# A change to a kernel

A Trainium2 kernel in Tile for eight cores. Each change is traced through the code before it is run; then its result is given, and at the end why.

## The inputs

From the reference program:

~~~python
kernel_name = 'mk_conv_seq_d2_conv_nchw64_120fea'
~~~

The reference program's inputs, by name, type and shape, before any split over the cores:

~~~text
x: bfloat16 [16, 64, 128, 128]
L0_conv_bias: bfloat16 [1, 64, 1, 1]
L0_conv_up_filter: bfloat16 [12, 12]
L0_conv_dn_filter: bfloat16 [12, 12]
L1_conv_ln1_w: bfloat16 [1, 64, 1, 1]
L1_conv_ln1_b: bfloat16 [1, 64, 1, 1]
L1_conv_pw1_w: bfloat16 [128, 64]
L1_conv_pw1_b: bfloat16 [128]
L1_conv_dw_w: bfloat16 [128, 1, 3, 3]
L1_conv_dw_b: bfloat16 [128]
L1_conv_sca_w: bfloat16 [64, 64]
L1_conv_sca_b: bfloat16 [64]
L1_conv_pw2_w: bfloat16 [64, 64]
L1_conv_pw2_b: bfloat16 [64]
L1_conv_ln2_w: bfloat16 [1, 64, 1, 1]
L1_conv_ln2_b: bfloat16 [1, 64, 1, 1]
L1_conv_pw3_w: bfloat16 [128, 64]
L1_conv_pw3_b: bfloat16 [128]
L1_conv_pw4_w: bfloat16 [64, 64]
L1_conv_pw4_b: bfloat16 [64]
L1_conv_beta1: bfloat16 [1, 64, 1, 1]
L1_conv_beta2: bfloat16 [1, 64, 1, 1]
~~~

## The kernel

This version passes the check below. Lines that stand in the diff are not repeated here, as marked.

~~~python
import numpy as np
import ml_dtypes
import concourse.bass as bass
from concourse import mybir
from concourse.libnrt import PhysicalAddress, get_dma_mask_from_physical
from concourse.replica_groups import logical_to_physical_core_id
BF = mybir.dt.bfloat16
F32 = mybir.dt.float32
F16 = mybir.dt.float16
ACT = mybir.ActivationFunctionType
ALU = mybir.AluOpType
AX = mybir.AxisListType
SLOPE = 0.2
GAIN = float(np.float32(np.sqrt(2.0)))
# ... lines 15 to 36 stand in the diff
        b = hh * 64
        indc[b + 0] = [1, 0, 1, 0]
        indc[b + 1] = [0, 1, 0, 1]
# ... lines 40 to 51 stand in the diff
        pool = lambda name, bufs: es.enter_context(tc.sbuf_pool(name=name, bufs=bufs))
        cst = pool("cst", 1)
# ... lines 54 to 61 stand in the diff
        sm = pool("sm", 2)
        psp = es.enter_context(tc.psum_pool(name="psp", bufs=4))
        es.enter_context(tc.manual_schedule(engines={mybir.EngineType.PE}))
        def ps():
            return psp.tile([128, 1024], F32, name="pst")
        busy = {"A": 0.0, "V": 0.0}
        def spend(e, n):
            busy[e] += n * (0.83 if e == "A" else 1.04) + 60
        def pick(n):
            e = "A" if busy["A"] + n * 0.83 <= busy["V"] + n * 1.04 else "V"
            spend(e, n)
            return e
        def copy(dst, src, n):
            if pick(n) == "A":
                nc.scalar.activation(dst, src, ACT.Copy)
            else:
                nc.vector.tensor_copy(dst, src)
        def relu(dst, src, n):
            if pick(n) == "A":
# ... lines 81 to 92 stand in the diff
                    c0 = ch * XC + o
                    nc.sync.dma_start(t[:, o:o + n], x[s, c0:c0 + n].rearrange("c h w -> h c w"))
                    nc.gpsimd.tensor_tensor(out=t[:, o:o + n], in0=t[:, o:o + n],
                                            in1=biasb[:, c0:c0 + n, None].to_broadcast([128, n, 128]), op=ALU.add)
                res.append(t)
            return res
        def bcast(name, n, key, eng=nc.scalar):
            t = cst.tile([128, n], BF, name=name)
            eng.dma_start(t[:], bass.AP(ins[key], 0, [[0, 128], [1, n]]))
            return t
        def const(name, arr, dt, eng=nc.scalar):
            d = nc.inline_tensor(arr, name=name + "_d")
            t = cst.tile(list(arr.shape), dt, name=name)
            eng.dma_start(t[:], d[:])
# ... lines 107 to 113 stand in the diff
        def factors(f, name, scale_u, scale_v):
            f3 = f[:].rearrange("p (a b) -> p a b", a=12)
            u = cst.tile([128, 14], F32, name=name + "u")
            v = cst.tile([128, 14], F32, name=name + "v")
            nc.gpsimd.memset(u[:], 0.0)
            nc.gpsimd.memset(v[:], 0.0)
            nc.vector.tensor_reduce(out=u[:, 1:13], in_=f3, axis=AX.X, op=ALU.add)
            s = cst.tile([128, 1], F32, name=name + "s")
            def rest():
                nc.vector.tensor_reduce(out=v[:, 1:13], in_=f3.rearrange("p a b -> p b a"), axis=AX.X, op=ALU.add)
                nc.vector.tensor_reduce(out=s[:], in_=u[:, 1:13], axis=AX.X, op=ALU.add)
                nc.vector.reciprocal(s[:], s[:])
                nc.vector.tensor_scalar(out=v[:], in0=v[:], scalar1=s[:], scalar2=scale_v, op0=ALU.mult, op1=ALU.mult)
                if scale_u != 1.0:
                    nc.vector.tensor_scalar(out=u[:], in0=u[:], scalar1=scale_u, scalar2=None, op0=ALU.mult)
            return u, v, rest
        def up_band(u, name):
            e0 = cst.tile([128, 7], F32, name=name + "e0")
            e1 = cst.tile([128, 6], F32, name=name + "e1")
            nc.vector.tensor_tensor(out=e0[:], in0=u[:, 0:13:2], in1=u[:, 1:14:2], op=ALU.add)
            nc.vector.tensor_tensor(out=e1[:], in0=u[:, 1:12:2], in1=u[:, 2:13:2], op=ALU.add)
            t = cst.tile([128, 256], BF, name=name)
            tv = t[:].rearrange("p (r a) -> p r a", a=2)
            for a, e, d0 in ((0, e0, 0), (1, e1, 1)):
                for k in range(7 - d0):
                    m = Z[:, ZB + d0 + k - 3:ZB + d0 + k - 3 + 128]
                    if k == 0:
                        nc.vector.tensor_scalar(out=tv[:, :, a], in0=m, scalar1=e[:, 0:1], scalar2=None, op0=ALU.mult)
                    else:
                        nc.vector.scalar_tensor_tensor(out=tv[:, :, a], in0=m, scalar=e[:, k:k + 1], in1=tv[:, :, a],
                                                       op0=ALU.mult, op1=ALU.add)
            return t
        def dn_band(u, name, eng=nc.vector):
            e = cst.tile([128, 13], F32, name=name + "e")
            eng.tensor_tensor(out=e[:], in0=u[:, 0:13], in1=u[:, 1:14], op=ALU.add)
            t = cst.tile([128, 70], BF, name=name)
            for k in range(13):
                c = ZB - 6 + k - 5
                m = Z[:, c:c + 139:2]
                if k == 0:
                    eng.tensor_scalar(out=t[:], in0=m, scalar1=e[:, 0:1], scalar2=None, op0=ALU.mult)
                else:
                    eng.scalar_tensor_tensor(out=t[:], in0=m, scalar=e[:, k:k + 1], in1=t[:], op0=ALU.mult, op1=ALU.add)
            return t
        def composite(A, D, scale, name):
            at = cst.tile([128, 256], BF, name=name + "at")
            pt = ps()
            for hi in range(2):
                nc.tensor.matmul(pt[:, hi * 128:(hi + 1) * 128], lhsT=A[:, hi * 128:(hi + 1) * 128], rhs=identb, start=True, stop=True)
            nc.scalar.activation(at[:], pt[:, 0:256], ACT.Copy)
            nc.tensor.matmul(pt[:, 512:579], lhsT=at[:, 0:128], rhs=D[:, 3:70], start=True, stop=False, skip_group_check=True)
            nc.tensor.matmul(pt[:, 573:640], lhsT=at[:, 128:256], rhs=D[:, 0:67], start=False, stop=True, skip_group_check=True)
            t = cst.tile([128, 128], BF, name=name)
            nc.scalar.activation(t[:], pt[:, 512:640], ACT.Copy, scale=scale)
            return t
        uu, uv, rest_u = factors(fu, "fu", 1.0, 1.0)
        Au = up_band(uu, "Au")
        rest_u()
        Av = up_band(uv, "Av")
        du, dv, rest_d = factors(fd, "fd", 0.5 * GAIN * (1.0 - SLOPE), 0.5)
        rest_d()
        Du = dn_band(du, "Du")
        Dv = dn_band(dv, "Dv")
        busy["V"] += 11000
        M = {}
        dwb = bcast("dwb", 1152, "L1_conv_dw_w", nc.sync)
        b1b = bcast("b1b", 128, "L1_conv_pw1_b", nc.sync)
# ... lines 181 to 187 stand in the diff
        keys64 = ["L1_conv_ln1_w", "L1_conv_ln1_b", "L1_conv_ln2_w", "L1_conv_ln2_b", "L1_conv_sca_b",
                  "L1_conv_pw2_b", "L1_conv_pw4_b", "L1_conv_beta1", "L1_conv_beta2"]
        for i, k in enumerate(keys64):
            for hh in range(2):
                nc.sync.dma_start(vecs[hh * 64:hh * 64 + 64, i:i + 1], bass.AP(ins[k], 0, [[1, 64], [1, 1]]))
        for j, k in enumerate(["L1_conv_dw_b", "L1_conv_pw3_b", "L1_conv_pw1_b"]):
            for hh in range(2):
                nc.sync.dma_start(vecs[hh * 64:hh * 64 + 64, 9 + 2 * j:11 + 2 * j], bass.AP(ins[k], 0, [[1, 64], [64, 2]]))
        dwp = cst.tile([128, 2, 9], BF, name="dwp")
        for hh in range(2):
            nc.sync.dma_start(dwp[hh * 64:hh * 64 + 64], bass.AP(ins["L1_conv_dw_w"], 0, [[9, 64], [576, 2], [1, 9]]))
        raws = {}
        for key, rows in (("pw1", 128), ("pw3", 128), ("pw2", 64), ("pw4", 64), ("sca", 64)):
            raw = cst.tile([rows, 2, 64], BF, name=key + "r")
            nc.sync.dma_start(raw[:], bass.AP(ins[f"L1_conv_{key}_w"], 0, [[64, rows], [0, 2], [1, 64]]))
# ... lines 203 to 212 stand in the diff
            nc.gpsimd.tensor_copy(vec[:, 0:15], vecs[:, 0:15])
            P["ln1w"], P["ln1b"], P["ln2w"], P["ln2b"], P["scab"], pw2b, pw4b, bt1, bt2 = [vec[:, i:i + 1] for i in range(9)]
            P["dwbias"], P["pw3b"], P["pw1b"] = vec[:, 9:11], vec[:, 11:13], vec[:, 13:15]
            dwsum = cst.tile([128, 2], F32, name="dwsum")
            nc.vector.tensor_reduce(out=dwsum[:], in_=dwp[:], axis=AX.X, op=ALU.add)
            P["dwsum"] = dwsum
            def wT(pt, o, key, rows):
                raw = raws[key]
                nc.tensor.matmul(pt[:, o:o + rows], lhsT=raw[:].rearrange("p a b -> p (a b)"), rhs=Z[0:rows, ZB:ZB + rows],
                                 start=True, stop=True)
            pt = ps()
            for o, key, rows in ((0, "pw1", 128), (128, "pw3", 128), (256, "pw2", 64), (320, "pw4", 64), (384, "sca", 64)):
                wT(pt, o, key, rows)
            wt = cst.tile([128, 448], F32, name="wt")
            nc.vector.tensor_copy(wt[:], pt[:, 0:448])
            w1T, w3T, w2T, w4T, scaT = wt[:, 0:128], wt[:, 128:256], wt[:, 256:320], wt[:, 320:384], wt[:, 384:448]
            P["w3T"] = w3T
            def dup(t, q, name, scale):
                d = cst.tile([128, 2, 64], F32, name=name)
                nc.gpsimd.tensor_scalar(out=d[:], in0=t[:, None, q * 64:q * 64 + 64].to_broadcast([128, 2, 64]), scalar1=scale,
                                        scalar2=None, op0=ALU.mult)
                return d
            P["w1d"] = [dup(w1T, q, f"w1d{q}", 0.5) for q in range(2)]
            P["w3d"] = [dup(w3T, q, f"w3d{q}", 0.5) for q in range(2)]
            P["scad"] = dup(scaT, 0, "scad", 1.0 / HW)
            Wb = cst.tile([128, 9, 128], F32, name="Wb")
            nc.gpsimd.tensor_tensor(out=Wb[:], in0=dwb[:].rearrange("p (o t) -> p t o", t=9),
                                    in1=w1T[:, None, :].to_broadcast([128, 9, 128]), op=ALU.mult)
            P["Wb"] = Wb
            tmp = cst.tile([128, 128, 9], F32, name="cftmp")
            nc.gpsimd.tensor_tensor(out=tmp[:], in0=dwb[:].rearrange("p (o t) -> p o t", t=9),
                                    in1=cmask[:, None, :].to_broadcast([128, 128, 9]), op=ALU.mult)
            CF = cst.tile([128, 128], F32, name="CF")
            nc.vector.tensor_reduce(out=CF[:], in_=tmp[:], axis=AX.X, op=ALU.add)
            P["CF"] = CF
            w2b = cst.tile([128, 64], F32, name="w2b")
            nc.gpsimd.tensor_tensor(out=w2b[:], in0=w2T, in1=beta1b[:], op=ALU.mult)
            w4b = cst.tile([128, 64], F16, name="w4b")
            nc.gpsimd.tensor_tensor(out=w4b[:], in0=w4T, in1=beta2b[:], op=ALU.mult)
            bias2 = cst.tile([128, 1], F32, name="bias2")
            nc.gpsimd.tensor_tensor(out=bias2[:], in0=pw2b, in1=bt1, op=ALU.mult)
# ... lines 254 to 261 stand in the diff
                for k in range(4):
                    nc.tensor.matmul(pt[:, k * 256:(k + 1) * 256], lhsT=xb[:, (g % 4) * 4 + k, :], rhs=Au[:], start=True, stop=True)
                t = s1p.tile([128, 4, 256], BF, name="s1t")
                copy(t[:].rearrange("p a b -> p (a b)"), pt[:], 1024)
                S1[g] = t
            def s2(g):
                t = S1.pop(g)
                Y[g] = []
                for k2 in range(2):
                    pt = ps()
                    for k in range(2):
                        for hi in range(2):
                            o = (k * 2 + hi) * 256
                            nc.tensor.matmul(pt[:, o:o + 256], lhsT=t[:, k2 * 2 + k, hi * 128:(hi + 1) * 128], rhs=Av[:], start=True, stop=True)
                    y = yp.tile([128, 2, 2, 256], BF, name="yt")
                    relu(y[:].rearrange("p a b c -> p (a b c)"), pt[:], 1024)
                    Y[g].append(y)
            def s3(g):
                ys = Y.pop(g)
                c0 = g * 4
                pt = ps()
                for k in range(4):
                    y = ys[k // 2]
                    for wj in range(2):
                        o = (wj * 4 + k) * 128
                        nc.tensor.matmul(pt[:, o:o + 67], lhsT=y[:, k % 2, 0, wj * 128:(wj + 1) * 128], rhs=Du[:, 3:70],
# ... lines 288 to 331 stand in the diff
                    else:
                        nc.vector.tensor_scalar(out=xi, in0=pt[:], scalar1=1.0, scalar2=None, op0=ALU.mult, op1=ALU.add,
                                                accum_out=st[:, 0, g:g + 1])
                    if pick(1100) == "A":
                        nc.scalar.activation(junk[:], xi, ACT.Square, accum_out=st[:, 1, g:g + 1])
                    else:
# ... lines 338 to 350 stand in the diff
            nc.vector.scalar_tensor_tensor(out=ve[:], in0=tot[:, 0:1], scalar=nm[:], in1=tot[:, 1:2], op0=ALU.mult, op1=ALU.add)
            nc.vector.tensor_scalar(out=ve[:], in0=ve[:], scalar1=0.0, scalar2=EPS, op0=ALU.max, op1=ALU.add)
            rs = sm.tile([128, 1], F32, name="rs")
            nc.gpsimd.tensor_tensor(out=rs[:], in0=ve[:], in1=mhalf[:], op=ALU.pow)
            return nm, rs
        def affine(nm, rs, w, b):
            sc = sm.tile([128, 1], F32, name="sc")
            nc.vector.tensor_tensor(out=sc[:], in0=rs[:], in1=w, op=ALU.mult)
            t = sm.tile([128, 1], F32, name="tt")
# ... lines 360 to 370 stand in the diff
            t1r = sm.tile([128, 128], F32, name="t1r")
            nc.vector.tensor_copy(t1r[:], t1[:].to_broadcast([128, 128]))
            yield
            pt = ps()
            for q in range(2):
                nc.tensor.matmul(pt[:, q:q + 1], lhsT=P["w1d"][q][:].rearrange("p a b -> p (a b)"), rhs=t1[:], start=True, stop=True)
            for q in range(2):
                nc.tensor.matmul(pt[:, 512 + q * 64:512 + q * 64 + 64], lhsT=t1r[:], rhs=P["w1d"][q][:, 0, :], start=True, stop=True)
            cr = sm.tile([128, 128], F32, name="cr")
            nc.vector.tensor_tensor(out=cr[:], in0=pt[:, 512:640], in1=b1b[:], op=ALU.add)
            CW = sm.tile([128, 128], F16, name="CW")
            nc.vector.tensor_tensor(out=CW[:], in0=cr[:], in1=P["CF"][:], op=ALU.mult)
            biasg = sm.tile([128, 2], F32, name="biasg")
            nc.vector.tensor_tensor(out=biasg[:], in0=pt[:, 0:2], in1=P["pw1b"], op=ALU.add)
# ... lines 385 to 396 stand in the diff
                        wo, wi, n = (0, 0, 128) if dx == 0 else ((1, 0, 127) if dx < 0 else (0, 1, 127))
                        for hh in range(2):
                            for j in range(2):
# ... lines 400 to 406 stand in the diff
                            cw = CW[hh * 64:hh * 64 + 64, q * 64:q * 64 + 64]
# ... lines 408 to 414 stand in the diff
                                                 start=False, stop=True, skip_group_check=True)
                ta = wk.tile([128, 2, 256], BF, name="ta")
                p2 = pt[:].rearrange("p (h q n) -> p h q n", h=2, q=2)
                nc.scalar.activation(ta[:], p2[:, :, 0, :], ACT.Identity, bias=biasg[:, 0:1])
                nc.vector.scalar_tensor_tensor(out=g[:, t], in0=p2[:, :, 1, :], scalar=biasg[:, 1:2], in1=ta[:],
                                               op0=ALU.add, op1=ALU.mult, accum_out=gacc[:, t:t + 1])
                spend("A", 512)
                spend("V", 512)
# ... lines 423 to 456 stand in the diff
                    nc.vector.scalar_tensor_tensor(out=junk[:, 0:512], in0=xr, scalar=1.0, in1=xr, op0=ALU.mult, op1=ALU.mult,
                                                   accum_out=acc[:, 1, k:k + 1])
                else:
                    nc.vector.scalar_tensor_tensor(out=xr, in0=p, scalar=P["bias2"][:], in1=xr, op0=ALU.add, op1=ALU.add,
                                                   accum_out=acc[:, 0, k:k + 1])
# ... lines 462 to 474 stand in the diff
            yield
            pt = ps()
            for q in range(2):
                nc.tensor.matmul(pt[:, q:q + 1], lhsT=P["w3d"][q][:].rearrange("p a b -> p (a b)"), rhs=t2[:], start=True, stop=True)
# ... lines 479 to 499 stand in the diff
                    rows = [4 * t + 2 * (tt - t), 4 * t + 4 + 2 * (tt - t)]
                    for q in range(2):
                        for hh in range(2):
                            for j in range(2):
                                o = hh * 512 + q * 256
                                nc.tensor.matmul(pt[j * 64:j * 64 + 64, o:o + 256], lhsT=W3[hh * 64:hh * 64 + 64, q * 64:q * 64 + 64],
                                                 rhs=X2[hh * 64:hh * 64 + 64, rows[j] * 128:rows[j] * 128 + 256],
                                                 start=True, stop=True, skip_group_check=True)
                    p2 = pt[:].rearrange("p (h q n) -> p h q n", h=2, q=2)
                    ta = wk.tile([128, 2, 256], BF, name="ta")
                    nc.scalar.activation(ta[:], p2[:, :, 0, :], ACT.Identity, bias=b3[:, 0:1])
                    g2 = wk.tile([128, 2, 256], BF, name="g2")
                    nc.vector.scalar_tensor_tensor(out=g2[:], in0=p2[:, :, 1, :], scalar=b3[:, 1:2], in1=ta[:], op0=ALU.add, op1=ALU.mult)
                    spend("A", 512)
                    spend("V", 512)
                    gts.append(g2)
                if prev is not None:
                    finish()
                prev = (t, gts)
# ... lines 519 to 600 stand in the diff
~~~

## The check

Each version is built for the chip and then run in the instruction-level simulator with its race detector on. The run must end, and the outputs must be finite and agree with the reference within bounds. A version can fail by a data race, a semaphore race, a deadlock, NaN or inf, wrong values, a read of memory that it has not written, or a refusal by the build. The simulator fills memory that was never written with NaN and refuses most reads of bytes that still belong to an earlier tile. Tile gives a tile its slot at its first write; tiles of one tag take their slots in the order in which the code first writes them, while other ready work may be reordered; a deadlock over slots is found when the kernel is built.

## Change 1, to the kernel above

~~~diff
--- before.py
+++ after.py
@@ -15,22 +15,24 @@
 EPS = 1e-6
 HW = 128 * 128
 def input_shard_spec():
-    return {"x": (("core_a", "core_b", "hbm"), None, None, None)}
+    return {"x": (("core_a", "core_b"), "hbm", None, None), "L0_conv_bias": (None, "hbm", None, None)}
 ZB = 12
 def _consts():
     bf = ml_dtypes.bfloat16
     z = (np.arange(152)[None, :] == np.arange(128)[:, None] + ZB).astype(bf)
     pair = (np.arange(128)[:, None] % 64 == np.arange(128)[None, :] % 64).astype(np.float32)
-    cmask = np.zeros((128, 9), np.float32)
+    pair4 = (np.arange(128)[:, None] % 32 == np.arange(128)[None, :] % 32).astype(np.float32)
+    cmask = np.zeros((8, 128, 9), np.float32)
     for hh in range(2):
         b = hh * 64
         row = 0 if hh == 0 else 2
         for d in range(3):
-            cmask[b + 0, d * 3 + 0] = -1
-            cmask[b + 1, d * 3 + 2] = -1
-            cmask[b + 2, row * 3 + d] = -1
-        cmask[b + 3, row * 3 + 0] = 1
-        cmask[b + 4, row * 3 + 2] = 1
+            cmask[:, b + 0, d * 3 + 0] = -1
+            cmask[:, b + 1, d * 3 + 2] = -1
+            cmask[hh::2, b + 2, row * 3 + d] = -1
+        cmask[hh::2, b + 3, row * 3 + 0] = 1
+        cmask[hh::2, b + 4, row * 3 + 2] = 1
+    cmask = cmask.reshape(1024, 9)
     indc = np.zeros((128, 4), np.float32)
     indr = np.zeros((128, 128), np.float32)
     for hh in range(2):
@@ -40,12 +42,12 @@
         indr[b + 2] = 1
         indr[b + 3, 0] = 1
         indr[b + 4, 127] = 1
-    return z, pair, cmask, indc.astype(bf), indr.astype(bf)
+    return z, pair, pair4, cmask, indc.astype(bf), indr.astype(bf)
 def kernel(tc, ins, outs):
     nc = tc.nc
     out = outs[0]
     x = ins["x"]
-    z_c, pair_c, cmask_c, indc_c, indr_c = _consts()
+    z_c, pair_c, pair4_c, cmask_c, indc_c, indr_c = _consts()
     from contextlib import ExitStack
     es = ExitStack()
     with es:
@@ -54,8 +56,9 @@
         xin = pool("xin", 4)
         s1p = pool("s1p", 4)
         yp = pool("yp", 6)
-        big = pool("big", 1)
-        xpp = pool("xpp", 2)
+        big = pool("big", 2)
+        xpp = pool("xpp", 1)
+        xsp = pool("xsp", 2)
         gp = pool("gp", 2)
         wk = pool("wk", 4)
         jk = pool("jk", 2)
@@ -81,12 +84,13 @@
                 nc.scalar.activation(dst, src, ACT.Relu)
             else:
                 nc.vector.tensor_scalar(out=dst, in0=src, scalar1=0.0, scalar2=None, op0=ALU.max)
-        NCH = 4
-        land = [nc.dram_tensor(f"land{s}", [NCH, 8, 128, 2048], BF) for s in range(2)]
+        NS, NCH = 4, 2
+        RW = 34 * 128
+        land = nc.dram_tensor("land", [NS, NCH, 8, 128, 2048], BF)
         XC = 16
         def load_x(s):
             res = []
-            for ch in range(64 // XC):
+            for ch in range(32 // XC):
                 t = xin.tile([128, XC, 128], BF, name="xch")
                 n = 4 if s == 0 and ch == 0 else XC
                 for o in range(0, XC, n):
@@ -107,7 +111,7 @@
             return t
         fu = bcast("fu", 144, "L0_conv_up_filter")
         Z = const("Z", z_c, BF)
-        biasb = bcast("biasb", 64, "L0_conv_bias")
+        biasb = bcast("biasb", 32, "L0_conv_bias")
         fd = bcast("fd", 144, "L0_conv_dn_filter")
         identb = Z[:, ZB:ZB + 128]
         xsA = load_x(0)
@@ -181,7 +185,11 @@
         beta1b = bcast("beta1b", 64, "L1_conv_beta1", nc.sync)
         beta2b = bcast("beta2b", 64, "L1_conv_beta2", nc.sync)
         pair = const("pair", pair_c, F32, nc.sync)
-        cmask = const("cmask", cmask_c, F32, nc.sync)
+        pair4 = const("pair4", pair4_c, F32, nc.sync)
+        cm_d = nc.inline_tensor(cmask_c, name="cmask_d")
+        cmask = cst.tile([128, 9], F32, name="cmask")
+        pid = nc.sync.partition_id()
+        nc.sync.dma_start(cmask[:], cm_d[bass.ds(pid * 128, 128), :])
         indc = const("indc", indc_c, BF, nc.sync)
         indr = const("indr", indr_c, BF, nc.sync)
         vecs = cst.tile([128, 16], BF, name="vecs")
@@ -203,10 +211,6 @@
             raws[key] = raw
         mhalf = cst.tile([128, 1], F32, name="mhalf")
         nc.gpsimd.memset(mhalf[:], -0.5)
-        T3 = big.tile([128, 3, 66, 2, 64], BF, name="T3")
-        for wj in range(3):
-            nc.gpsimd.memset(T3[:, wj, 0, 0, :], 0.0)
-            nc.gpsimd.memset(T3[:, wj, 65, 1, :], 0.0)
         P = {}
         def prep():
             vec = cst.tile([128, 16], F32, name="vec")
@@ -254,8 +258,11 @@
             bias4 = cst.tile([128, 1], F32, name="bias4")
             nc.gpsimd.tensor_tensor(out=bias4[:], in0=pw4b, in1=bt2, op=ALU.mult)
             P["w2b"], P["w4b"], P["bias2"], P["bias4"] = w2b, w4b, bias2, bias4
-        def l0(s, xs):
+        def l0(s, xs, T3):
             S1, Y = {}, {}
+            for wj in range(3):
+                nc.gpsimd.memset(T3[:, wj, 0, 0, :], 0.0)
+                nc.gpsimd.memset(T3[:, wj, 33, 3, :], 0.0)
             def s1(g):
                 xb = xs[g // 4]
                 pt = ps()
@@ -288,44 +295,46 @@
                                          start=True, stop=False, skip_group_check=True)
                         nc.tensor.matmul(pt[:, o + 61:o + 128], lhsT=y[:, k % 2, 1, wj * 128:(wj + 1) * 128], rhs=Du[:, 0:67],
                                          start=False, stop=True, skip_group_check=True)
-                src = pt[:].rearrange("p (w c h e) -> p w h e c", c=4, w=2, h=2)
+                src = pt[:].rearrange("p (w c b e) -> p w b e c", c=4, w=2, b=4)
                 for wj in range(2):
-                    copy(T3[:, wj, 1:65, :, c0:c0 + 4].rearrange("p e h c -> p h e c"), src[:, wj], 512)
+                    copy(T3[:, wj, 1:33, :, c0:c0 + 4].rearrange("p e b c -> p b e c"), src[:, wj], 512)
             def p3(g):
                 c0 = g * 8
                 pt = ps()
                 for k in range(8):
                     nc.tensor.matmul(pt[:, k * 128:(k + 1) * 128], lhsT=xs[c0 // 16][:, (c0 + k) % 16, :], rhs=M["u"][:], start=True, stop=True)
-                copy(T3[:, 2, 1:65, :, c0:c0 + 8].rearrange("p e h c -> p h e c"),
-                     pt[:].rearrange("p (c h e) -> p h e c", c=8, h=2), 1024)
-            for g in range(18):
-                if g < 16:
+                copy(T3[:, 2, 1:33, :, c0:c0 + 8].rearrange("p e b c -> p b e c"),
+                     pt[:].rearrange("p (c b e) -> p b e c", c=8, b=4), 1024)
+            for g in range(10):
+                if g < 8:
                     s1(g)
                 if s == 0 and g == 2:
                     M["u"] = composite(Au, Du, SLOPE / (1.0 - SLOPE), "Mu")
                     M["v"] = composite(Av, Dv, 1.0, "Mv")
-                if 0 <= g - 1 < 16:
+                if 0 <= g - 1 < 8:
                     s2(g - 1)
                 if g >= 2:
                     s3(g - 2)
                     if g % 2 == 1:
                         p3((g - 3) // 2)
                 yield
-        def step4(XP, st):
+        def step4(s, T3, XS):
+            xr = XS[:, 0:RW].rearrange("p (e w) -> p e w", w=128)
+            st = sm.tile([128, 2, 4], F32, name="bst")
             for wj in range(3):
-                nc.gpsimd.tensor_copy(T3[:, wj, 0, 1, :], T3[:, wj, 64, 0, :])
-                nc.gpsimd.tensor_copy(T3[:, wj, 65, 0, :], T3[:, wj, 1, 1, :])
-            for g in range(9):
+                nc.gpsimd.tensor_copy(T3[:, wj, 0, 1:4, :], T3[:, wj, 32, 0:3, :])
+                nc.gpsimd.tensor_copy(T3[:, wj, 33, 0:3, :], T3[:, wj, 1, 1:4, :])
+            for gi, g in enumerate((0, 1, 4, 2, 3)):
                 pt = ps()
-                rows = range(1 + 8 * g, 9 + 8 * g) if g < 8 else (0, 65)
+                rows = range(1 + 8 * g, 9 + 8 * g) if g < 4 else (0, 33)
                 for k, rr in enumerate(rows):
                     o = k * 128
-                    lhs = [T3[:, wj, rr].rearrange("p h c -> p (h c)") for wj in range(3)]
+                    lhs = [T3[:, wj, rr].rearrange("p b c -> p (b c)") for wj in range(3)]
                     nc.tensor.matmul(pt[:, o:o + 128], lhsT=lhs[2], rhs=M["v"][:], start=True, stop=False, skip_group_check=True)
                     nc.tensor.matmul(pt[:, o:o + 67], lhsT=lhs[0], rhs=Dv[:, 3:70], start=False, stop=False, skip_group_check=True)
                     nc.tensor.matmul(pt[:, o + 61:o + 128], lhsT=lhs[1], rhs=Dv[:, 0:67], start=False, stop=True, skip_group_check=True)
-                if g < 8:
-                    xi = XP[:, 1 + 8 * g:9 + 8 * g, :].rearrange("p a b -> p (a b)")
+                if g < 4:
+                    xi = xr[:, 1 + 8 * g:9 + 8 * g, :].rearrange("p a b -> p (a b)")
                     junk = jk.tile([128, 1024], BF, name="junk")
                     if pick(1100) == "A":
                         nc.scalar.activation(xi, pt[:], ACT.Copy, accum_out=st[:, 0, g:g + 1])
@@ -338,13 +347,19 @@
                         nc.vector.scalar_tensor_tensor(out=junk[:], in0=xi, scalar=1.0, in1=xi, op0=ALU.mult, op1=ALU.mult,
                                                        accum_out=st[:, 1, g:g + 1])
                 else:
-                    copy(XP[:, 0:66:65, :], pt[:, 0:256].rearrange("p (a b) -> p a b", a=2), 256)
+                    copy(xr[:, 0:34:33, :], pt[:, 0:256].rearrange("p (a b) -> p a b", a=2), 256)
+                if gi == 2:
+                    exchange(s, XS, 0)
                 yield
-        def rstd(me, scale):
+            mv = sm.tile([128, 2], F32, name="mv")
+            nc.vector.tensor_reduce(out=mv[:], in_=st[:], axis=AX.X, op=ALU.add)
+            yield
             pt = ps()
-            nc.tensor.matmul(pt[:, 0:2], lhsT=pair[:], rhs=me[:], start=True, stop=True)
-            tot = sm.tile([128, 2], F32, name="tot")
-            nc.vector.tensor_scalar(out=tot[:], in0=pt[:, 0:2], scalar1=0.5 * scale, scalar2=None, op0=ALU.mult)
+            nc.tensor.matmul(pt[:, 0:2], lhsT=pair4[:], rhs=mv[:], start=True, stop=True)
+            nc.vector.tensor_scalar(out=XS[:, RW:RW + 4].bitcast(F32), in0=pt[:, 0:2], scalar1=1.0 / HW, scalar2=None, op0=ALU.mult)
+            exchange(s, XS, 1)
+            yield
+        def rstd(tot):
             ve = sm.tile([128, 1], F32, name="ve")
             nm = sm.tile([128, 1], F32, name="nm")
             nc.vector.tensor_scalar(out=nm[:], in0=tot[:, 0:1], scalar1=-1.0, scalar2=None, op0=ALU.mult)
@@ -360,11 +375,12 @@
             nc.vector.scalar_tensor_tensor(out=t[:], in0=nm[:], scalar=sc[:], in1=b, op0=ALU.mult, op1=ALU.add)
             return sc, t
         taps = [(0, 0)] + [(dy, dx) for dy in (-1, 0, 1) for dx in (-1, 0, 1) if (dy, dx) != (0, 0)]
-        def l1(s, XP, st, emit):
-            xint = XP[:, 1:65, :].rearrange("p a b -> p (a b)")
-            mv = sm.tile([128, 2], F32, name="mv")
-            nc.vector.tensor_reduce(out=mv[:], in_=st[:], axis=AX.X, op=ALU.add)
-            nm, rs = rstd(mv, 1.0 / 8192)
+        def conv(s, R):
+            XP = XPs[s]
+            xr = XP[:, 0:RW].rearrange("p (e w) -> p e w", w=128)
+            tot = sm.tile([128, 2], F32, name="tot")
+            nc.vector.tensor_copy(tot[:], XP[:, RW:RW + 4].bitcast(F32))
+            nm, rs = rstd(tot)
             sc, t1 = affine(nm, rs, P["ln1w"], P["ln1b"])
             Wc = sm.tile([128, 9, 128], F16, name="Wc")
             nc.vector.tensor_scalar(out=Wc[:], in0=P["Wb"][:], scalar1=sc[:], scalar2=None, op0=ALU.mult)
@@ -385,12 +401,12 @@
             nc.vector.tensor_tensor(out=biasg[:], in0=biasg[:], in1=P["dwsum"][:], op=ALU.mult)
             nc.vector.tensor_tensor(out=biasg[:], in0=biasg[:], in1=P["dwbias"], op=ALU.add)
             yield
-            g = gp.tile([128, 16, 2, 256], BF, name="gt")
-            gacc = sm.tile([128, 16], F32, name="gacc")
-            for t in range(16):
+            g = gp.tile([128, 8, 2, 256], BF, name="gt")
+            gacc = sm.tile([128, 8], F32, name="gacc")
+            for t in range(8):
                 pt = ps()
                 pv = pt[:].rearrange("p (h q r w) -> p h q r w", h=2, q=2, r=2)
-                rows = [2 * t, 32 + 2 * t]
+                rows = [2 * t, 16 + 2 * t]
                 for q in range(2):
                     for ti, (dy, dx) in enumerate(taps):
                         tap = (dy + 1) * 3 + dx + 1
@@ -400,7 +416,7 @@
                                 r0 = rows[j] + 1 + dy
                                 nc.tensor.matmul(pv[j * 64:j * 64 + 64, hh, q, :, wo:wo + n],
                                                  lhsT=Wc[hh * 64:hh * 64 + 64, tap, q * 64:q * 64 + 64],
-                                                 rhs=XP[hh * 64:hh * 64 + 64, r0:r0 + 2, wi:wi + n],
+                                                 rhs=xr[hh * 64:hh * 64 + 64, r0:r0 + 2, wi:wi + n],
                                                  start=(ti == 0), stop=False, skip_group_check=True)
                     for hh in range(2):
                         for j in range(2):
@@ -408,7 +424,7 @@
                             nc.tensor.matmul(pv[j * 64:j * 64 + 64, hh, q, :, 0:128:127], lhsT=cw,
                                              rhs=indc[hh * 64:hh * 64 + 64, :].rearrange("p (a b) -> p a b", a=2),
                                              start=False, stop=True, skip_group_check=True)
-                            edge = (hh == 0 and rows[j] == 0, hh == 1 and rows[j] + 1 == 63)
+                            edge = (hh == 0 and rows[j] == 0, hh == 1 and rows[j] + 1 == 31)
                             if any(edge):
                                 nc.tensor.matmul(pv[j * 64:j * 64 + 64, hh, q, 0 if edge[0] else 1, :], lhsT=cw,
                                                  rhs=indr[hh * 64:hh * 64 + 64, :],
@@ -423,34 +439,43 @@
                 yield
             gs = sm.tile([128, 1], F32, name="gs")
             nc.vector.tensor_reduce(out=gs[:], in_=gacc[:], axis=AX.X, op=ALU.add)
-            yield
+            R["g"], R["gs"] = g, gs
+        def rest(s, R):
+            X2 = XPs[s][:, 128:128 * 33]
+            balance = s == NS - 1
+            g, gs = R["g"], R["gs"]
             pt = ps()
             nc.tensor.matmul(pt[:, 0:1], lhsT=P["scad"][:].rearrange("p a b -> p (a b)"), rhs=gs[:], start=True, stop=True)
+            part = sm.tile([128, 1], F32, name="part")
+            nc.vector.tensor_copy(part[:], pt[:, 0:1])
+            swap(s, 0, part, sums[:, s, 0:1])
+            yield
+            yield
+            lg = sm.tile([128, 1], F32, name="lg")
+            nc.vector.tensor_tensor(out=lg[:], in0=part[:], in1=sums[:, s, 0:1], op=ALU.add)
             wsc = sm.tile([128, 1], F32, name="wsc")
-            nc.scalar.activation(wsc[:], pt[:, 0:1], ACT.Sigmoid, bias=P["scab"])
+            nc.scalar.activation(wsc[:], lg[:], ACT.Sigmoid, bias=P["scab"])
             W2 = sm.tile([128, 64], F16, name="W2")
             nc.vector.tensor_scalar(out=W2[:], in0=P["w2b"][:], scalar1=wsc[:], scalar2=None, op0=ALU.mult)
             yield
             def second(W, src, first, fin):
                 pt = ps()
-                row1 = first[1]
-                if s == 1:
-                    nc.tensor.matmul(pt[:, 512:1024], lhsT=identb, rhs=xint[:, row1 * 128:row1 * 128 + 512], start=True, stop=False,
+                if balance:
+                    nc.tensor.matmul(pt[:, 512:1024], lhsT=identb, rhs=X2[:, first[1] * 128:first[1] * 128 + 512], start=True, stop=False,
                                      skip_group_check=True)
                 for i, gt in enumerate(src):
                     for hh in range(2):
                         for j in range(2):
                             o = j * 512 + i * 256
                             nc.tensor.matmul(pt[hh * 64:hh * 64 + 64, o:o + 256], lhsT=W[j * 64:j * 64 + 64, :],
-                                             rhs=gt[j * 64:j * 64 + 64, hh, :], start=not (s == 1 and j == 1), stop=True,
+                                             rhs=gt[j * 64:j * 64 + 64, hh, :], start=not (balance and j == 1), stop=True,
                                              skip_group_check=True)
                 for j in range(2):
-                    fin(j, first[j], pt[:, j * 512:(j + 1) * 512], s == 1 and j == 1)
-            X2 = xint
-            acc = sm.tile([128, 2, 16], F32, name="acc")
-            def fin2(j, row, p, added):
+                    fin(first[j], pt[:, j * 512:(j + 1) * 512], balance and j == 1)
+            acc = sm.tile([128, 2, 8], F32, name="acc")
+            def fin2(row, p, added):
                 k = row // 4
-                xr = xint[:, row * 128:row * 128 + 512]
+                xr = X2[:, row * 128:row * 128 + 512]
                 junk = jk.tile([128, 1024], BF, name="junk")
                 if added:
                     nc.scalar.activation(xr, p, ACT.Identity, bias=P["bias2"][:], accum_out=acc[:, 0, k:k + 1])
@@ -462,13 +487,22 @@
                     nc.scalar.activation(junk[:, 0:512], xr, ACT.Square, accum_out=acc[:, 1, k:k + 1])
                 spend("A", 600)
                 spend("V", 512)
-            for t in range(0, 16, 2):
-                second(W2, [g[:, t], g[:, t + 1]], [2 * t, 32 + 2 * t], fin2)
+            for t in range(0, 8, 2):
+                second(W2, [g[:, t], g[:, t + 1]], [2 * t, 16 + 2 * t], fin2)
                 yield
             me = sm.tile([128, 2], F32, name="me")
             nc.vector.tensor_reduce(out=me[:], in_=acc[:], axis=AX.X, op=ALU.add)
             yield
-            nm, rs = rstd(me, 1.0 / 8192)
+            pt = ps()
+            nc.tensor.matmul(pt[:, 0:2], lhsT=pair[:], rhs=me[:], start=True, stop=True)
+            half = sm.tile([128, 2], F32, name="half")
+            nc.vector.tensor_scalar(out=half[:], in0=pt[:, 0:2], scalar1=1.0 / HW, scalar2=None, op0=ALU.mult)
+            swap(s, 1, half, sums[:, s, 1:3])
+            yield
+            yield
+            tot = sm.tile([128, 2], F32, name="tot")
+            nc.vector.tensor_tensor(out=tot[:], in0=half[:], in1=sums[:, s, 1:3], op=ALU.add)
+            nm, rs = rstd(tot)
             sc, t2 = affine(nm, rs, P["ln2w"], P["ln2b"])
             W3 = sm.tile([128, 128], F16, name="W3")
             nc.vector.tensor_scalar(out=W3[:], in0=P["w3T"], scalar1=sc[:], scalar2=None, op0=ALU.mult)
@@ -479,21 +513,21 @@
             b3 = sm.tile([128, 2], F32, name="b3")
             nc.vector.tensor_tensor(out=b3[:], in0=pt[:, 0:2], in1=P["pw3b"], op=ALU.add)
             yield
-            def fin4(j, row, p, added):
+            def fin4(row, p, added):
+                xr = X2[:, row * 128:row * 128 + 512]
                 if added:
-                    nc.scalar.activation(X2[:, row * 128:row * 128 + 512], p, ACT.Identity, bias=P["bias4"][:])
+                    nc.scalar.activation(xr, p, ACT.Identity, bias=P["bias4"][:])
                     spend("A", 512)
-                    return
-                nc.vector.scalar_tensor_tensor(out=X2[:, row * 128:row * 128 + 512], in0=p, scalar=P["bias4"][:],
-                                               in1=X2[:, row * 128:row * 128 + 512], op0=ALU.add, op1=ALU.add)
-                spend("V", 512)
+                else:
+                    nc.vector.scalar_tensor_tensor(out=xr, in0=p, scalar=P["bias4"][:], in1=xr, op0=ALU.add, op1=ALU.add)
+                    spend("V", 512)
             prev = None
             def finish():
                 t, gts = prev
                 second(P["w4b"], gts, [4 * t, 4 * t + 4], fin4)
                 if t % 4 == 2:
-                    emit(s, t // 4, XP)
-            for t in range(0, 16, 2):
+                    gather(s, t // 4)
+            for t in range(0, 8, 2):
                 gts = []
                 for tt in (t, t + 1):
                     pt = ps()
@@ -519,82 +553,75 @@
                 yield
             finish()
             yield
-        outv = out.rearrange("(r s) c (h k e) w -> s k r h c (e w)", s=2, h=2, k=NCH)
-        def gather(cc, s, ch, XP, sem, lands, in_dram):
-            src = XP[:, 1:65, :].rearrange("p (k e) w -> p k (e w)", k=NCH)[:, ch]
-            whole = [lands[r] for r in range(1, 8)]
-            for arm in tc.SwitchCoreId([mybir.EngineType.Pool, mybir.EngineType.SP], n=128):
+        outv = out.rearrange("n c (q h k e) w -> n q k h c (e w)", q=2, h=2, k=NCH)
+        def arms(engines):
+            for arm in tc.SwitchCoreId(engines, n=128):
                 rank = arm.logical % 8
-                me = arm.pa.phys
-                tgt = logical_to_physical_core_id(arm.logical - rank, arm.node_id_4, trn_type="TRN2")
+                phys = [logical_to_physical_core_id(arm.logical - rank + r, arm.node_id_4, trn_type="TRN2") for r in range(8)]
+                yield arm, rank, phys
+        def send(arm, rank, phys, to, dst, src, sem):
+            pa = PhysicalAddress.from_phys(phys[to], node_id=arm.node_id_4)
+            cc.remote_dma(dst, src, remote_sem=sem, pid=pa.pnc, routing_id=pa.rid,
+                          dma_engine_mask=get_dma_mask_from_physical(phys[rank], phys[to]))
+        def arrivals(rank, phys, frm, n):
+            return n * bin(get_dma_mask_from_physical(phys[frm], phys[rank])).count("1")
+        cuts = [0, 17 * 128, RW + 4]
+        def exchange(s, XS, part):
+            sl = slice(cuts[part], cuts[part + 1])
+            XP = XPs[s]
+            for arm, rank, phys in arms([mybir.EngineType.Pool, mybir.EngineType.SP]):
+                q, peer = rank % 2, rank ^ 1
+                for h in range(2):
+                    own = (2 * q + h) * 32
+                    nc.sync.dma_start(XP[h * 64 + 32 * q:h * 64 + 32 * q + 32, sl], XS[own:own + 32, sl])
+                for h in range(2):
+                    far = (2 * (1 - q) + h) * 32
+                    send(arm, rank, phys, peer, XP[h * 64 + 32 * q:h * 64 + 32 * q + 32, sl], XS[far:far + 32, sl], cc.sems[s])
+                if part == 1:
+                    cc.wait_inc(cc.sems[s], arrivals(rank, phys, peer, 4), acquire=[XP[:]])
+        def swap(s, k, src, dst):
+            sem = cc.sems[NS + 2 * s + k]
+            for arm, rank, phys in arms([mybir.EngineType.Pool]):
+                send(arm, rank, phys, rank ^ 1, dst, src[:], sem)
+                cc.wait_inc(sem, arrivals(rank, phys, rank ^ 1, 1), acquire=[dst])
+        def gather(s, ch):
+            sem = cc.sems[3 * NS + s * NCH + ch]
+            src = XPs[s][:, 128 + ch * 2048:128 + ch * 2048 + 2048]
+            for arm, rank, phys in arms([mybir.EngineType.Pool, mybir.EngineType.SP]):
                 if rank == 0:
-                    cc.wait_entry_barrier(synchronizes=whole)
-                    nc.sync.dma_start(outv[s, ch, 0], src)
-                    inc = 0
+                    nc.sync.dma_start(outv[s, 0, ch], src)
+                    cc.wait_inc(sem, sum(arrivals(rank, phys, r, 1) for r in range(1, 8)), acquire=[land[s, ch, r] for r in range(1, 8)])
                     for r in range(1, 8):
-                        peer = logical_to_physical_core_id(arm.logical - rank + r, arm.node_id_4, trn_type="TRN2")
-                        inc += bin(get_dma_mask_from_physical(peer, me)).count("1")
-                    cc.wait_inc(sem, inc, acquire=whole)
-                    for r in range(1, 8):
-                        d = lands[r]
-                        nc.sync.dma_start(outv[s, ch, r], d.rearrange("(h c) n -> h c n", h=2) if r in in_dram else d)
+                        nc.sync.dma_start(outv[4 * (r // 2) + s, r % 2, ch], land[s, ch, r].rearrange("(h c) n -> h c n", h=2))
                 else:
-                    pa = PhysicalAddress.from_phys(tgt, node_id=arm.node_id_4)
-                    cc.remote_dma(lands[rank], src, remote_sem=sem, pid=pa.pnc, routing_id=pa.rid,
-                                  dma_engine_mask=get_dma_mask_from_physical(me, tgt))
-        def dram_lands(s, ch):
-            return [land[s][ch, r] for r in range(8)]
-        def new_xp():
-            return xpp.tile([128, 66, 128], BF, name="XP"), sm.tile([128, 2, 8], F32, name="bst")
-        def run(gen, n=1):
+                    send(arm, rank, phys, 0, land[s, ch, rank], src, sem)
+        XPs = [xpp.tile([128, RW + 4], BF, name=f"XP{s}") for s in range(NS)]
+        sums = cst.tile([128, NS, 3], F32, name="sums")
+        def take(gen, n=1):
             for _ in range(n):
                 if next(gen, "end") == "end":
-                    return False
-            return True
-        with tc.collective(replica_groups=[list(range(8))], shared_outs=[land[0][:]], sems=NCH, alternate_barrier_sems=True) as cc:
-            a0 = l0(0, xsA)
-            run(a0, 8)
+                    return
+        with tc.collective(replica_groups=[list(range(8))], shared_outs=[land[:], sums[:]] + [t[:] for t in XPs],
+                           sems=NS * (3 + NCH)) as cc:
+            def front(s, xs):
+                T3 = big.tile([128, 3, 34, 4, 32], BF, name="T3")
+                XS = xsp.tile([128, RW + 4], BF, name="XS")
+                yield from l0(s, xs, T3)
+                yield from step4(s, T3, XS)
+            f = front(0, xsA)
+            take(f, 5)
             prep()
-            run(a0, 99)
-            XA, stA = new_xp()
-            run(step4(XA, stA), 99)
-            b0 = l0(1, load_x(1))
-            XB, stB = new_xp()
-            def bseq():
-                yield from b0
-                yield from step4(XB, stB)
-            b = bseq()
-            a1 = l1(0, XA, stA, lambda s, ch, XP: gather(cc, s, ch, XP, cc.sems[ch], dram_lands(s, ch), range(8)))
-            run(b)
-            run(a1)
-            run(b)
-            run(a1)
-            for t in range(16):
-                run(a1)
-                run(b, 1 + t % 2)
-            run(b, 99)
-            lands = {}
-            b1 = l1(1, XB, stB, lambda s, ch, XP: gather(cc2, s, ch, XP, cc2.sems[ch], *lands[ch]))
-            run(a1)
-            run(b1)
-            run(a1)
-            run(b1)
-            for t in range(16):
-                run(b1)
-                run(a1, 2 if t < 4 else 1)
-            run(a1, 99)
-        run(b1)
-        run(b1)
-        run(b1, 8)
-        lt = big.tile([128, 12, 2048], BF, name="T3")
-        lx = [xin.tile([128, XC, 128], BF, name="xch") for _ in range(4)]
-        lg = gp.tile([128, 16, 2, 256], BF, name="gt")
-        units = [lt[:, k] for k in range(12)] + [t[:].rearrange("p a b -> p (a b)") for t in lx]
-        units += [lg[:].rearrange("p a b c -> p (a b c)").rearrange("p (u n) -> p u n", u=4)[:, k] for k in range(4)]
-        it = iter(units)
-        lands[0] = dram_lands(1, 0), range(8)
-        for ch in range(1, NCH):
-            us = [None] + [next(it, None) for r in range(1, 8)]
-            lands[ch] = [u if u is not None else dram_lands(1, ch)[r] for r, u in enumerate(us)], [r for r in range(8) if us[r] is None]
-        with tc.collective(replica_groups=[list(range(8))], shared_outs=[land[1][:], lt[:], lg[:]] + [t[:] for t in lx], sems=NCH, alternate_barrier_sems=True) as cc2:
-            run(b1, 999)
+            take(f, 99)
+            R = [{} for _ in range(NS)]
+            for s in range(NS):
+                jobs = [(conv(s, R[s]), 11, 0.10, 1.0)]
+                if s + 1 < NS:
+                    jobs.append((front(s + 1, load_x(s + 1)), 17, 0.0, 0.95))
+                if s > 0:
+                    jobs.append((rest(s - 1, R[s - 1]), 17, 0.05, 0.9))
+                order = sorted((a + (b - a) * (k + 0.5) / n, i) for i, (_, n, a, b) in enumerate(jobs) for k in range(n))
+                for _, i in order:
+                    take(jobs[i][0])
+                for gen, *_ in jobs:
+                    take(gen, 99)
+            take(rest(NS - 1, R[NS - 1]), 99)
~~~

### Trace

1. The diff in order:
- Spec: `x` is split over core_a and core_b by sample and over hbm by channel. `L0_conv_bias` is split over hbm.
- Constants: `pair4` is new, and `cmask` becomes [1024, 9], sliced by `pid * 128`.
- Pools: `big` 2, `xpp` 1 (tags XP0 to XP3), `xsp` 2. `land` is [4, 2, 8, 128, 2048].
- `l0`, `step4`: 32 channels in four bands of 32 rows. `T3` is [128, 3, 34, 4, 32].
- `rstd`, `conv`, `rest`: statistics and sums are split over two cores, with `exchange` and `swap`.
- `gather`: two chunks per sample, all landing in DRAM. `wait_entry_barrier` and `alternate_barrier_sems` are dropped.
- One collective with 20 semaphores, and a new interleaving.

2. Space. Large tiles per partition: xin 16384, s1p 8192, yp 12288, T3 2×26112, XP about 4×8736, XS about 2×8736, gt 2×8192, ta and g2 8192, junk 4096. The sum is about 170,200. Constants add about 24,700 and `sm` about 9,200, giving roughly 204,000 against about 208 KiB. It fits by more than 5 KiB. PSUM is unchanged: four tiles of two banks.

3. `l0`. `for g in range(10)`: s1 runs groups 0..7, s3 writes c0 = 0..28, and p3 runs at g = 3, 5, 7, 9 with c0 = 0, 8, 16, 24. All 32 channels and e = 1..32 are written. `M["u"]` is built at g = 2, before the first p3. Does the split match PSUM? Each channel's 128 columns are (b e), 4×32, as in `"p (w c b e) -> p w b e c"`.

4. Halo rows. `T3[:, wj, 0, 1:4, :]` comes from row 32 of bands 0..2, and `T3[:, wj, 33, 0:3, :]` from row 1 of bands 1..3. The two remaining corners are zeroed by `memset`, so rows 0 and 33 are complete when g = 4 of `step4` reads them.

5. `step4` order is 0, 1, 4, 2, 3. Is everything in part 0 written by gi = 2? Part 0 is columns 0..17*128, rows 0..16. g = 0 writes 1..8, g = 1 writes 9..16, g = 4 writes 0 and 33. Part 1 is rows 17..33 plus four elements: g = 2 and 3 write 17..32, row 33 is done, and the statistics are written just before `exchange(s, XS, 1)`. No element is sent before its write.

6. Statistics. `pair4` sums the four bands of a channel, and 1/HW gives the mean over 4×32×128 = 16384. `XS[:, RW:RW + 4].bitcast(F32)` starts at byte 8704, a multiple of 4, and holds two floats. The copy moves raw bytes as bf16. Could the low halves look like NaN? Some may as bf16, but a same-dtype copy changes no bits and the reader bitcasts back. Whether a checker objects to such patterns in a DMA is not shown.

7. `exchange`. Core q keeps bands 2q and 2q+1 at partitions h*64+32q. The peer sends its channels into h*64+32(1−q). For q = 0, h = 1: own is XS[32:64] to XP[64:96], and the peer writes XP[96:128] from its band 2*(1−1)+1 = 1. Bands and channels agree, and the four 32-partition blocks cover XP.

8. Semaphore of `exchange`: two sends in each part, four from one peer. `arrivals(rank, phys, peer, 4)` counts all of them, and there is one wait. The Trainium skill's DMA page warns that partial counts on a shared semaphore prove nothing; here the full total is awaited. Indices: 0..3 for exchange, `NS + 2 * s + k` = 4..11, `3 * NS + s * NCH + ch` = 12..19. All 20 are distinct and each is used once.

9. Deadlock across cores? In `swap` the send stands before the wait, and both peers run the same program. Rank 0's `gather` waits for sends from the others; those need rank 0 only for its earlier exchanges and swaps. With a common order no cycle forms.

10. The removed `cc.wait_entry_barrier(synchronizes=whole)`. Can a remote write arrive while the target still holds another tile? XP0..XP3 have a tag each with one buffer, `sums` is a constant tile, and `land` has its own region per (s, ch, r). None is reused, and all stand in `shared_outs`. Rank 0 also sends now. How the collective places its entry handshake is not printed, so this stays a residual risk.

11. `conv`. Rows are [2t, 16+2t]: t = 0 gives 0 and 16, t = 7 gives 14 and 30, so r0+1 reaches at most 33. The image edge is corrected at hh = 0 row 0 and hh = 1 row 31 on every core. Is that wrong on inner bands? `cmask[hh::2, b + 2, ...]` is nonzero only for q = hh, so CF's row and corner terms vanish elsewhere. `pid` must have the parity of `rank`; the names support that. The index is `pid * 128` into 1024 rows.

12. `rest`. Part sums use 1/HW on each core's half and are added to the peer's. `half` uses `pair` times 1/HW, replacing 0.5/8192. `sums` columns 0 and 1:3 are disjoint per s. `acc` index row//4 takes 0..3 and 4..7. `finish` at t = 2 and 6 gathers chunks 0 and 1, rows 0..15 and 16..31, which have all been through `fin4`.

13. Output. `outv[4 * (r // 2) + s, r % 2, ch]` matches H as (q h k e) = 2·2·2·16 and partitions as (h c).

14. Slots under the interleaving. `gt` has two: conv(s) writes one while rest(s−1) reads the other, and rest(s−1) is drained before conv(s+1). T3, XS and xch (two tiles per sample, four slots) alternate likewise. conv has 10 printed yields and an end, matching 11; front has 10+5+2 = 17. `R["g"]` is set before rest(s) begins. Of the short `sm` tags that both conv and rest make, all but `tt` are released within their own steps; `tt` is read one step later and has two slots.

15. Weighing. No certain fault appears. The riskiest access is the remote write into XP, closed by `cc.wait_inc(cc.sems[s], arrivals(rank, phys, peer, 4), acquire=[XP[:]])` before `conv` reads. The unseen handshake, the dynamic `pid` slice and the bitcast columns leave some doubt. The forecast is that it passes.

Verdict before the run: it passes the check (chance of passing: 73 in 100).

### Result

The version produced NaN or inf.

~~~text
concourse.bass_interp.WorkerFailure: Worker process crashed during simulation: 4 (exit code 1), 7 (exit code 1), 8 (exit code 1)
Worker 4 raised bass_rust.NonfiniteError: XS_310 has 1 nan elements, 0.0014334862385321102%
(The other workers' errors are in this exception's `raised`, and on stderr.)
~~~

## Trying a fix

Step 6 named the mechanism but left the checker open. 1/69760 is 0.0014335%, and 69760 = 32 × (4356 − 2176): one part 1 slice in `exchange`. One bf16-read low half of an `XS` float looks NaN. The statistics must travel as ordinary bf16 numbers, here a rounded value plus remainder.

~~~diff
--- before.py
+++ after.py
@@ -357,5 +357,8 @@
             pt = ps()
             nc.tensor.matmul(pt[:, 0:2], lhsT=pair4[:], rhs=mv[:], start=True, stop=True)
-            nc.vector.tensor_scalar(out=XS[:, RW:RW + 4].bitcast(F32), in0=pt[:, 0:2], scalar1=1.0 / HW, scalar2=None, op0=ALU.mult)
+            sx = sm.tile([128, 2], F32, name="sx")
+            nc.vector.tensor_scalar(out=sx[:], in0=pt[:, 0:2], scalar1=1.0 / HW, scalar2=None, op0=ALU.mult)
+            nc.vector.tensor_copy(XS[:, RW:RW + 2], sx[:])
+            nc.vector.tensor_tensor(out=XS[:, RW + 2:RW + 4], in0=sx[:], in1=XS[:, RW:RW + 2], op=ALU.subtract)
             exchange(s, XS, 1)
             yield
@@ -380,5 +383,5 @@
             xr = XP[:, 0:RW].rearrange("p (e w) -> p e w", w=128)
             tot = sm.tile([128, 2], F32, name="tot")
-            nc.vector.tensor_copy(tot[:], XP[:, RW:RW + 4].bitcast(F32))
+            nc.vector.tensor_tensor(out=tot[:], in0=XP[:, RW:RW + 2], in1=XP[:, RW + 2:RW + 4], op=ALU.add)
             nm, rs = rstd(tot)
             sc, t1 = affine(nm, rs, P["ln1w"], P["ln1b"])
~~~

All four extra columns are now finite bf16 values whenever the statistics are finite, and their sum keeps about 16 significant bits, enough for the mean and variance. The slices, sends and semaphore counts stay as they were. The new `sm` tag is tiny against the spare space. The main risk is a second fault that the crash hid, in the later swaps, gathers or slot order. Chance of passing: 74 in 100.

The patched version passed the check.

The run confirms that the sums XP receives are accurate enough and that no further fault of this check was hidden; the patched version was not run on a chip. "The statistics must travel as ordinary bf16 numbers" is too strong: `swap` sends F32 tiles, and an F32 tile with its own destination would do here. The patch quiets the check, since the bytes sent before were already right. It gives up exact floats.

## Why change 1 failed

The rule comes from the message: the simulator judges a DMA's operands in the dtype of the view through which they are read, here BF, since `exchange` slices `XS` without a bitcast. A finite float's high half is never NaN as bf16, but its low half is arbitrary mantissa bits. Before the change `step4` kept the statistics in the F32 tile `bst`, which no DMA touched. On a chip these copies would carry the right bytes: only the checker objects.

The trace in hindsight. Step 6 reached the place and let it go: it answered "Some may as bf16" and left the checker open. Step 15 then called the remote write into XP the riskiest access, kept the bitcast columns only as some doubt, and forecast a pass. The printed code gave the rest: `xsp.tile([128, RW + 4], BF, name="XS")` is sent under its BF dtype, and the check lists "NaN or inf" as a failure apart from "wrong values". There are 128 × 2 low halves per core and sample, 8192 over eight cores and four samples. `pair4` gives the four partitions of a channel the same sums, so 2048 of them are independent. With 254 NaN patterns in 65,536, about eight of those would be hits if the low bits are evenly spread, so a failure was nearly certain.

Step 9 treats `cc.wait_inc` as something that holds rank 0; by default it executes nothing and gates later accesses of the `acquire=` buffers. Its conclusion does not depend on that. The entry-barrier doubt of step 10 concerns lines that the patched version does not restore either.

To carry over. When floats are packed into a bf16 tile through `bitcast` and then moved under the tile's own dtype, expect this simulator to read their low halves as bf16, and estimate how many can be NaN. Byte-exact transport does not satisfy a check on the dtype of the view that is read.
